# A change to a kernel

A Trainium2 kernel in raw Bass. Each change is traced through the code before it is run; then its result is given, and at the end why.

## The inputs

From the reference program:

~~~python
kernel_name = 'mk_gnn_preln_d4_gnn_r16_1abbb4'
~~~

The reference program's inputs, by name, type and shape:

~~~text
x: float32 [3125, 128]
src: int32 [100000]
dst: int32 [100000]
edge_attr_64: float32 [100000, 64]
edge_weight: float32 [100000]
L0_gnn_W: float32 [3, 128, 128]
L0_gnn_a_src: float32 [3, 128]
L0_gnn_a_dst: float32 [3, 128]
L0_gnn_b: float32 [3, 128]
L1_gnn_mW1: float32 [320, 128]
L1_gnn_mb1: float32 [128]
L1_gnn_mW2: float32 [128, 128]
L1_gnn_mb2: float32 [128]
L1_gnn_mW3: float32 [128, 128]
L1_gnn_mb3: float32 [128]
L1_gnn_uW1: float32 [256, 128]
L1_gnn_ub1: float32 [128]
L1_gnn_uW2: float32 [128, 128]
L1_gnn_ub2: float32 [128]
L1_gnn_gamma: float32 [128]
L1_gnn_beta: float32 [128]
L2_gnn_Wl0: float32 [128, 128]
L2_gnn_bl0: float32 [128]
L2_gnn_Wr0: float32 [128, 128]
L2_gnn_br0: float32 [128]
L2_gnn_att0: float32 [4, 32]
L2_gnn_bias0: float32 [128]
L2_gnn_g0: float32 [128]
L2_gnn_b0: float32 [128]
L2_gnn_Wl1: float32 [128, 128]
L2_gnn_bl1: float32 [128]
L2_gnn_Wr1: float32 [128, 128]
L2_gnn_br1: float32 [128]
L2_gnn_att1: float32 [4, 32]
L2_gnn_bias1: float32 [128]
L2_gnn_g1: float32 [128]
L2_gnn_b1: float32 [128]
L3_gnn_W1: float32 [128, 128]
L3_gnn_b1: float32 [128]
L3_gnn_g1: float32 [128]
L3_gnn_be1: float32 [128]
L3_gnn_W2: float32 [128, 128]
L3_gnn_b2: float32 [128]
L3_gnn_g2: float32 [128]
L3_gnn_be2: float32 [128]
~~~

## The kernel

This version passes the check below. Parts that the changes do not touch are left out, as marked.

~~~python
import concourse.bass as bass
from concourse import mybir
from contextlib import ExitStack, contextmanager
F32 = mybir.dt.float32
I32 = mybir.dt.int32
BF16 = mybir.dt.bfloat16
ALU = mybir.AluOpType
ACT = mybir.ActivationFunctionType
AX = mybir.AxisListType
N = 3125
# ... lines 11 to 34 stand in the diff
def phase(nc, *names):
    sems = [nc.alloc_semaphore(name=f"{n}_{nc.next_id()}") for n in names]
    yield sems
    nc.clear_and_free_semaphores(sems)
    nc.all_engine_barrier()
def buffers(nc, ctx):
    def sb(name, shape, dt=F32):
        return ctx.enter_context(nc.sbuf_tensor(f"{name}_{nc.next_id()}", shape, dt))
    def pb(name, shape, dt=F32):
        return ctx.enter_context(nc.psum_tensor(f"{name}_{nc.next_id()}", shape, dt))
    return sb, pb
def chained(eng, sem):
    count = [0]
    def step(ins):
        count[0] += 1
        ins.then_inc(sem, 1)
        eng.wait_ge(sem, count[0])
        return count[0]
    return step
def wait(eng, sem, value):
    if not isinstance(value, int) or value > 0:
        eng.wait_ge(sem, value)
def group_at(i, r):
    return i + r // RING, r % RING
def pipeline(nc, eng, c, depth, step):
# ... lines 60 to 62 left out
        _, values = nc.values_load_multi_w_load_instructions(
            c.gblk[0:1, bass.ds(g, n)], engines=[eng.engine], min_val=0, max_val=NB - 1,
            skip_runtime_bounds_check_because="the sort counts the blocks that end before a group, NB - 1 at most")
# ... lines 66 to 76 left out
    last = RING * turns + 1
    b = blocks(last, NG - last)
    for s in range(last, NG):
        step(plain(s, b, last))
# ... lines 81 to 270 stand in the diff
                           allow_small_or_imprecise_dtypes=True)
                    g.iota(c.minus_p[:, :], [[0, 1]], base=0, channel_multiplier=-1,
                           allow_small_or_imprecise_dtypes=True)
                    g.memset(c.ones[:, :], 1.0).then_inc(consts, 1)
                    g.memset(c.ident[:, :], 0.0).then_inc(consts, 1)
                    g.wait_ge(consts, 2)
                    g.affine_select(out=c.ident[:, :], in_=c.ident[:, :], compare_op=ALU.not_equal, fill=1.0,
                                    base=0, pattern=[[-1, P]], channel_multiplier=1).then_inc(consts, 1)
                    g.wait_ge(consts, 3)
                    g.tensor_copy(c.identb[:, :], c.ident[:, :])
def normalise(nc, c, x, out, relu=True, scale=None, shift=None, add_to=None, elu=False):
    with ExitStack() as ctx:
        sb, pb = buffers(nc, ctx)
# ... lines 284 to 290 left out
        rows = sb("ln_rows", [BN, 2, D])
# ... lines 292 to 298 left out
                def _(sp):
                    if not plain:
                        sp.dma_start(rows[:, 0, :], scale.partition_broadcast(BN)).then_inc(rows_in, 16)
                        sp.dma_start(rows[:, 1, :], shift.partition_broadcast(BN)).then_inc(rows_in, 16)
# ... lines 303 to 349 left out
        sb, pb = buffers(nc, ctx)
# ... lines 351 to 398 left out
                def _(sp):
                    if table is not None:
                        sp.wait_ge(added, NB)
                        sp.dma_start(table.rearrange("(b p) f -> p b f", p=BN), out[:, :, 0:table_cols]) \
                            .then_inc(stored, 16)
                        sp.wait_ge(stored, 16)
# ... lines 405 to 429 left out
        ins = pe.matmul(ps[0:BN, q * P:(q + 1) * P], c.dlob[:, bass.ds(g, 1), q].to_broadcast([P, BN]), c.identb[:, :],
                        start=True, stop=True)
    return ins
def one_hot(ve, c, out, g, weight=None):
# ... lines 434 to 438 left out
        ins = ve.tensor_scalar(out[:, k, :], c.iota[:, :], c.dlo[:, bass.ds(g, 1), k], weight(k), ALU.is_equal, ALU.mult)
    return ins
GA = 131
GW = 136
PART = 2 * GA
PARTS = 3
def gat_pass(nc, c, table):
    with ExitStack() as ctx:
        sb, pb = buffers(nc, ctx)
        rows = [sb(f"rows{r}", [P, TG, GW]) for r in range(RING)]
        idxb = [sb(f"idxb{r}", [P, TG], I32) for r in range(RING)]
        dist = sb("dist", [BN, GE])
        hott = [sb(f"hott{r}", [BN, GE], BF16) for r in range(RING)]
        pen = [sb(f"pen{k}", [BN, GE]) for k in range(2)]
        hotp = [sb(f"hotp{k}", [P, TG, BN]) for k in range(2)]
        parts = sb("parts", [P, TG, PARTS], BF16)
        srow = sb("srow", [TG * PARTS, P], BF16)
        sel = sb("sel", [TG * PARTS, TG, BN], BF16)
        junk = sb("junk", [BN, GE])
# ... lines 458 to 659 left out
        sb, pb = buffers(nc, ctx)
# ... lines 661 to 668 left out
                def _(sp):
                    sp.dma_start(wx[:, 0:D], w).then_inc(w_in, 16)
                    with nc.allow_non_contiguous_dma("one column"):
                        sp.dma_start(a2[:, 0:1], a_src.rearrange("(f a) -> f a", a=1)).then_inc(w_in, 16)
                        sp.dma_start(a2[:, 1:2], a_dst.rearrange("(f a) -> f a", a=1)).then_inc(w_in, 16)
                @block.tensor
                def _(pe):
                    pe.wait_ge(w_in, 48)
                    pe.transpose(pw[:, :], wx[:, 0:D], c.ident[:, :]).then_inc(w_turned, 1)
                    pe.wait_ge(w_out, 1)
                    pe.matmul(pa[:, :], wt[:, :], a2[:, :], start=True, stop=True).then_inc(wa, 1)
# ... lines 680 to 690 left out
        parts = c.rows[:, :, :].bitcast(BF16)
# ... lines 692 to 705 left out
                def _(sp):
                    sp.wait_ge(split, 1)
                    sp.dma_start(table.rearrange("(b p) f -> p b f", p=BN), c.rows[:, :, :]).then_inc(stored, 16)
                    sp.wait_ge(stored, 16)
def gat_norm(nc, c, bias, out, add_to=None):
    with ExitStack() as ctx:
        sb, pb = buffers(nc, ctx)
# ... lines 713 to 719 left out
        ps = [pb(f"ps_bn{k}", [BN, D]) for k in range(2)]
        with phase(nc, "v", "b_in", "z_ready", "mean_ready", "centred", "squared", "var_ready", "std_ready") as \
                (v, b_in, z_ready, mean_ready, centred, squared, var_ready, std_ready):
            with nc.Block() as block:
                @block.sync
                def _(sp):
                    sp.dma_start(bias_r[:, 0, :], bias.partition_broadcast(BN)).then_inc(b_in, 16)
                @block.vector
                def _(ve):
# ... lines 729 to 734 left out
                    ve.tensor_tensor(z[:, :, :], z[:, :, :], bias_r[:, :, :].to_broadcast(full), ALU.add).then_inc(z_ready, 1)
                    ve.wait_ge(mean_ready, 1)
                    step(ve.tensor_scalar(mean[:, 0, :], ps[0][:, :], 1.0 / N, None, ALU.mult))
                    ve.tensor_tensor(z[:, :, :], z[:, :, :], mean[:, :, :].to_broadcast(full), ALU.subtract).then_inc(centred, 1)
# ... lines 739 to 746 left out
                def _(act):
                    act.wait_ge(centred, 1)
                    act.activation(sq[:, :, :], z[:, :, :], ACT.Square).then_inc(squared, 1)
                    act.wait_ge(var_ready, 1)
                    act.activation(std[:, 0, :], ps[1][:, :], ACT.Sqrt, bias=eps[:, 0:1], scale=1.0 / N).then_inc(std_ready, 1)
                @block.tensor
                def _(pe):
# ... lines 754 to 760 stand in the diff
        with nc.Block() as block:
            @block.sync
            def _(sp):
                for dst, src in pairs:
                    sp.dma_start(dst, src).then_inc(loaded, 16)
                sp.wait_ge(loaded, 16 * len(pairs))
MA = D + 2
def mlp_pass(nc, c, table, recs, w1, b1, w2, b2):
    with ExitStack() as ctx:
        sb, pb = buffers(nc, ctx)
        rows = [sb(f"rows{r}", [P, TG, D]) for r in range(RING)]
        feat = [sb(f"feat{r}", [P, TG, EF]) for r in range(RING)]
        idxb = [sb(f"idxb{r}", [P, TG], I32) for r in range(RING)]
        hot = [sb(f"hot{r}", [P, TG, BN]) for r in range(RING)]
        dist = sb("dist", [BN, GE])
        hott = [sb(f"hott{k}", [BN, GE], BF16) for k in range(2)]
# ... lines 777 to 783 left out
        b2r = sb("b2r", [P, 1, D])
        ps_tgt = pb("ps_tgt", [P, 512])
        ps_featt = pb("ps_featt", [P, 512])
# ... lines 787 to 793 stand in the diff
                (idx_ready, in0, in1, in2, in3, in4, in5, in6, in7, feat0, feat1, feat2, feat3, feat4, feat5, feat6, feat7, w_in, ones_set,
                 hot_ready, tgt_ready, dist_ready, hott_ready, featt_ready, featt_out,
                 sum1, gelu1, sum2, biased, wcol, gelu2, agg_done, acc_done, begun):
            rows_in, feat_in = (in0, in1, in2, in3, in4, in5, in6, in7), (feat0, feat1, feat2, feat3, feat4, feat5, feat6, feat7)
            with nc.Block() as block:
                @block.gpsimd
                def _(g):
                    gather_rows(g, table, rows, idxb, idx_ready, rows_in, agg_done, begun)
                @block.sync
                def _(sp):
                    sp.dma_start(w1c[:, :], w1[2 * D:2 * D + EF, :]).then_inc(w_in, 16)
                    sp.dma_start(w2s[:, :], w2).then_inc(w_in, 16)
                    with nc.allow_non_contiguous_dma("one column"):
                        sp.dma_start(b1c[:, :], b1.rearrange("(f a) -> f a", a=1)).then_inc(w_in, 16)
                    sp.dma_start(b2r[:, 0, :], b2.partition_broadcast(P)).then_inc(w_in, 16)
                    def load(i, r):
                        wait(sp, featt_ready, RING * i + r - RING + 1)
                        sp.dma_start(feat[r][:, :, :], rv[:, bass.ds(RING * i + r, 1), :, 0:EF] if not isinstance(i, int)
                                     else rv[:, RING * i + r, :, 0:EF]).then_inc(feat_in[r], 16)
# ... lines 813 to 820 left out
                def _(pe):
                    pe.wait_ge(w_in, 64)
                    pe.wait_ge(ones_set, 2)
                    def step(stages):
                        last, mid, first = stages
# ... lines 826 to 931 left out
def gatv2_pass(nc, c, table, att):
    with ExitStack() as ctx:
        sb, pb = buffers(nc, ctx)
        SC = TG * HEADS
        CUT = SC + HEADS
        rows = [sb(f"rows{r}", [P, TG, D]) for r in range(RING)]
        idxb = [sb(f"idxb{r}", [P, TG], I32) for r in range(RING)]
        hot = [sb(f"hot{r}", [P, TG, BN]) for r in range(RING)]
        hott = [sb(f"hott{r}", [BN, GE], BF16) for r in range(RING)]
# ... lines 941 to 945 left out
        parts = [sb(f"parts{k}", [P, P], BF16) for k in range(2)]
# ... lines 947 to 949 left out
        junk = [sb(f"junk{k}", [BN, GE]) for k in range(2)]
# ... lines 951 to 990 left out
                def _(sp):
                    with nc.allow_non_contiguous_dma("one column"):
                        sp.dma_start(attc[:, :], att.rearrange("h (f a) -> (h f) a", a=1)).then_inc(w_in, 16)
# ... lines 994 to 1221 left out
def gcn_pass(nc, c, table):
    with ExitStack() as ctx:
        sb, pb = buffers(nc, ctx)
        rows = [sb(f"rows{r}", [P, TG, D]) for r in range(RING)]
        idxb = [sb(f"idxb{r}", [P, TG], I32) for r in range(RING)]
        hot = [sb(f"hot{k}", [P, TG, BN]) for k in range(2)]
        ps_acc = [pb(f"ps_acc{k}", [BN, 512]) for k in range(2)]
        with phase(nc, "idx_ready", "in0", "in1", "in2", "in3", "in4", "in5", "in6", "in7", "hot_ready", "agg_done", "acc_done", "begun") as \
                (idx_ready, in0, in1, in2, in3, in4, in5, in6, in7, hot_ready, agg_done, acc_done, begun):
            rows_in = (in0, in1, in2, in3, in4, in5, in6, in7)
            with nc.Block() as block:
                @block.gpsimd
                def _(g):
                    gather_rows(g, table, rows, idxb, idx_ready, rows_in, agg_done, begun)
                @block.scalar
                def _(act):
                    first_idx(act, c, idxb, idx_ready)
                    def step(stages):
                        if stages[0]:
                            next_idx(act, c, idxb, idx_ready, rows_in, *stages[0][0:2])
                    pipeline(nc, act, None, 2, step)
                @block.vector
                def _(ve):
                    def step(stages):
                        last, first = stages
# ... lines 1247 to 1251 left out
                        if last:
# ... lines 1253 to 1256 left out
                            ve.tensor_tensor(c.acc[:, bass.ds(b, 1), 0:D], c.acc[:, bass.ds(b, 1), 0:D],
                                             ps_acc[k][:, 0:D].unsqueeze(1), ALU.add).then_inc(acc_done, 1)
                    pipeline(nc, ve, c, 2, step)
                @block.tensor
                def _(pe):
                    def step(stages):
                        if stages[0]:
                            i, r, _ = stages[0]
                            g, k = RING * i + r, r % 2
                            pe.wait_ge(rows_in[r], (i + 1) * (16 * TG))
                            pe.wait_ge(hot_ready, g + 1)
# ... lines 1268 to 1279 left out
def vector_steps(nc, build):
    with phase(nc, "v") as (v,):
        with nc.Block() as block:
            @block.vector
            def _(ve):
                build(ve, chained(ve, v))
def gnn_kernel(nc, a, out):
# ... lines 1287 to 1295 stand in the diff
        c.x = sb("x", full)
        c.h = sb("h", full)
        c.idx = sb("idx", [P, NG + RING, TG], I32)
        c.dlo = sb("dlo", [P, NG, TG])
        c.dlob = sb("dlob", [P, NG, TG], BF16)
        c.wgt = sb("wgt", [P, NG, TG])
        c.gblk = sb("gblk", [1, NG], I32)
        c.iota = sb("iota", [P, BN])
        c.ident = sb("ident", [P, P])
        c.identb = sb("identb", [P, P], BF16)
        c.minus_p = sb("minus_p", [P, 1])
        c.ones = sb("ones_pp", [P, P])
        c.acc = sb("acc", [BN, NB, GW])
# ... lines 1309 to 1317 stand in the diff
            for l in range(3):
                gat_tables(nc, c, c.h, a["L0_gnn_W"][l], a["L0_gnn_a_src"][l], a["L0_gnn_a_dst"][l], gat_tab)
                gat_pass(nc, c, gat_tab)
                gat_norm(nc, c, a["L0_gnn_b"][l], c.h, add_to=c.x if l == 2 else None)
        normalise(nc, c, c.x, c.h)
        with ExitStack() as layer:
# ... lines 1324 to 1329 left out
            add = lb("add", full)
            cnt = lb("cnt", [BN, 2, NB])
# ... lines 1332 to 1338 left out
            def before(ve, step):
# ... lines 1340 to 1395 left out
        with ExitStack() as layer:
# ... lines 1397 to 1407 left out
                    def _(ve):
                        step = chained(ve, v)
                        step(ve.tensor_scalar(has[:, :], c.deg[:, :], 0.0, None, ALU.is_gt))
                        ve.tensor_scalar(dinv[:, :], c.deg[:, :], 1e-12, None, ALU.max).then_inc(deg_ready, 1)
                        ve.wait_ge(root_ready, 1)
                        step(ve.reciprocal(dinv[:, :], dinv[:, :]))
                        step(ve.tensor_tensor(dinv[:, :], dinv[:, :], has[:, :], ALU.mult))
                    @block.scalar
                    def _(act):
                        act.wait_ge(deg_ready, 1)
                        act.activation(dinv[:, :], dinv[:, :], ACT.Sqrt).then_inc(root_ready, 1)
            for l in range(2):
# ... lines 1420 to 1426 left out
                vector_steps(nc, after)
                n = str(l + 1)
                normalise(nc, c, c.other, c.h, scale=a["L3_gnn_g" + n], shift=a["L3_gnn_be" + n],
                          add_to=c.x if l == 1 else None)
        with phase(nc, "stored") as (stored,):
# ... lines 1432 to 1439 stand in the diff
    from concourse import mybir as _mybir
    from concourse.bass_utils import run_bass_kernel_spmd as _run
    nc = _bacc.Bacc("TRN2", target_bir_lowering=False, num_devices=1)
# ... lines 1443 to 1451 left out
~~~

## The check

Each version is built for the chip and then run in the instruction-level simulator with its race detector on. The run must end, and the outputs must be finite and agree with the reference within bounds. A version can fail by a data race, a semaphore race, a deadlock, NaN or inf, wrong values, a read of memory that it has not written, or a refusal by the build. The simulator fills memory that was never written with NaN and refuses most reads of bytes that still belong to an earlier tile.

## Change 1, to the kernel above

~~~diff
--- before.py
+++ after.py
@@ -11,24 +11,29 @@
 E = 100000
 D = 128
 P = 128
-BN = 125
-NB = N // BN
+BN = 128
+NB = (N + BN - 1) // BN
+NODES = NB * BN
+REST = N - (NB - 1) * BN
+CELLS = NB
 TG = 4
 GE = TG * P
 NG = (E + NB * (GE - 1)) // GE
 SLOTS = NG * GE
-EP = 125
-EC = E // EP
+ET = 784
+LT = E - (P - 1) * ET
+HT = 16
+SEG = 7
 EF = 64
 META = 4
 REC = EF + META
 SC_T = 8
-LD_G = 11
 RING = 8
 HEADS = 4
 HD = D // HEADS
 EPS = 1e-5
 BIG = float(2 ** 100)
+OUTSIDE = -1048576.0
 class Chip:
     pass
 @contextmanager
@@ -81,190 +86,336 @@
 def sort_edges(nc, c, src, dst, w, ea, recs):
     with ExitStack() as ctx:
         sb, pb = buffers(nc, ctx)
-        FR = SLOTS // P // 8
+        vals = sb("vals", [P, ET, 2], BF16)
+        meta = sb("meta", [P, ET, META])
+        iota32 = sb("iota32", [P, 32], BF16)
+        before = sb("before", [CELLS, ET + 1, NB])
+        base = sb("base", [CELLS, NB])
+        gend = sb("gend", [CELLS, NB])
+        count_cells(nc, c, src, dst, w, recs, vals, meta, iota32, before, base, gend)
+        scatter_records(nc, c, ea, recs, vals, meta, iota32, before, base, gend)
+def edge_pieces(load, flat, tile):
+    head = flat[0:(P - 1) * ET].rearrange("(p t) -> p t", p=P - 1)
+    load(tile[0:112, :], head[0:112, :])
+    load(tile[112:P - 1, :], head[112:P - 1, :])
+    load(tile[P - 1:P, 0:LT], flat[(P - 1) * ET:E].rearrange("(p t) -> p t", p=1))
+def count_cells(nc, c, src, dst, w, recs, vals, meta, iota32, before, base, gend):
+    with ExitStack() as ctx:
+        sb, pb = buffers(nc, ctx)
+        FR = SLOTS // P // 16
         blank = sb("blank", [P, FR, REC])
-        dst_i = sb("dst_i", [EP, EC], I32)
-        src_i = sb("src_i", [EP, EC], I32)
-        w_f = sb("w_f", [EP, EC])
-        dst_f = sb("dst_f", [EP, EC])
-        blk = sb("blk", [EP, EC])
-        off = sb("off_by", [EP, EC])
-        oh = sb("oh", [EP, EC])
-        ones = sb("ones", [EP, EC])
-        scan = sb("scan", [EP, EC])
-        rank = sb("rank", [EP, EC])
-        tmp_i = sb("tmp_i", [EP, EC], I32)
-        pos = sb("pos", [EP, EC], I32)
-        meta = sb("meta", [EP, EC, META])
-        bid = sb("bid", [EP, NB])
-        upper = sb("upper", [EP, EP])
-        tot = sb("tot", [EP, NB])
-        cnt = sb("cnt", [EP, NB])
-        fl = sb("fl", [EP, NB])
-        fl_i = sb("fl_i", [EP, NB], I32)
-        gt = sb("gt", [EP, NB])
-        gend = sb("gend", [EP, NB])
-        base = sb("base", [EP, NB])
+        dst_i = sb("dst_i", [P, ET], I32)
+        src_i = sb("src_i", [P, ET], I32)
+        w_f = sb("w_f", [P, ET])
+        blk_i = sb("blk_i", [P, ET], I32)
+        low_i = sb("low_i", [P, ET], I32)
+        blk_f = sb("blk_f", [P, ET])
+        ones = sb("ones", [CELLS, SEG * HT])
+        upper = sb("upper", [CELLS, CELLS])
+        hot = [sb(f"hot{k}", [P, HT, 2, 32], BF16) for k in range(2)]
+        cnt = sb("cnt", [CELLS, NB])
+        cnt_i = sb("cnt_i", [CELLS, NB], I32)
+        fl = sb("fl", [CELLS, NB])
+        ps_h = [pb(f"ps_h{k}", [CELLS, 512]) for k in range(2)]
+        ps_b = pb("ps_b", [CELLS, 2, NB])
+        with phase(nc, "edges_in", "src_in", "w_in", "blanked", "blank_set", "consts", "cleared", "v", "vals_ready",
+                   "hot_ready", "counted", "counts_out", "tot_ready", "cnt_ready") as \
+                (edges_in, src_in, w_in, blanked, blank_set, consts, cleared, v, vals_ready,
+                 hot_ready, counted, counts_out, tot_ready, cnt_ready):
+            with nc.Block() as block:
+                @block.sync
+                def _(sp):
+                    sp.wait_ge(cleared, 3)
+                    edge_pieces(lambda to, of: sp.dma_start(to, of).then_inc(edges_in, 16), dst, dst_i)
+                    edge_pieces(lambda to, of: sp.dma_start(to, of).then_inc(src_in, 16), src, src_i)
+                    edge_pieces(lambda to, of: sp.dma_start(to, of).then_inc(w_in, 16), w, w_f)
+                    sp.wait_ge(blank_set, 4)
+                    for k in range(16):
+                        rows = P * FR
+                        sp.dma_start(recs[k * rows:(k + 1) * rows, :].rearrange("(p a) f -> p a f", p=P),
+                                     blank[:, :, :]).then_inc(blanked, 16)
+                    sp.wait_ge(blanked, 16 * 16)
+                @block.gpsimd
+                def _(g):
+                    g.iota(iota32[:, :], [[1, 32]], base=0, channel_multiplier=0,
+                           allow_small_or_imprecise_dtypes=True).then_inc(consts, 1)
+                    g.memset(ones[:, :], 1.0).then_inc(consts, 1)
+                    g.memset(upper[:, :], 1.0).then_inc(consts, 1)
+                    g.wait_ge(consts, 3)
+                    g.affine_select(out=upper[:, :], in_=upper[:, :], compare_op=ALU.is_gt, fill=0.0,
+                                    base=0, pattern=[[1, CELLS]], channel_multiplier=-1).then_inc(consts, 1)
+                    g.memset(blank[:, :, :], 0.0).then_inc(blank_set, 1)
+                    g.wait_ge(blank_set, 1)
+                    g.memset(blank[:, :, EF + 1:EF + 2], -1.0).then_inc(blank_set, 1)
+                    g.memset(blank[:, :, EF + 3:EF + 4], OUTSIDE).then_inc(blank_set, 1)
+                    g.memset(before[:, 0:1, :], 0.0).then_inc(blank_set, 1)
+                @block.vector
+                def _(ve):
+                    step = chained(ve, v)
+                    ve.memset(dst_i[:, :], 1 << 20).then_inc(cleared, 1)
+                    ve.memset(src_i[:, :], 1 << 20).then_inc(cleared, 1)
+                    ve.memset(w_f[:, :], 0.0).then_inc(cleared, 1)
+                    ve.wait_ge(edges_in, 48)
+                    step(ve.tensor_scalar(blk_i[:, :], dst_i[:, :], 7, None, ALU.arith_shift_right))
+                    ve.tensor_copy(vals[:, :, 1], blk_i[:, :])
+                    step(ve.tensor_copy(blk_f[:, :], blk_i[:, :]))
+                    ve.wait_ge(src_in, 48)
+                    step(ve.tensor_scalar(low_i[:, :], src_i[:, :], 7, None, ALU.arith_shift_right))
+                    step(ve.tensor_copy(vals[:, :, 0], low_i[:, :]))
+                    ve.wait_ge(consts, 4)
+                    ve.wait_ge(blank_set, 4)
+                    def seen(q):
+                        ve.wait_ge(counts_out, SEG * (q + 1))
+                        for b in range(NB):
+                            if q:
+                                start = before[:, q * SEG * HT, b:b + 1]
+                                ve.wait_ge(v, before_seg)
+                            span = before[:, q * SEG * HT + 1:(q + 1) * SEG * HT + 1, b]
+                            ins = ve.tensor_tensor_scan(span, ones[:, :], span, start if q else 0.0, ALU.mult, ALU.add)
+                        return step(ins)
+                    before_seg = 0
+                    for n in range(ET // HT):
+                        wait(ve, counted, n - 1)
+                        ve.tensor_tensor(hot[n % 2][:, :, :, :].rearrange("p t a j -> p (t a) j"),
+                                         iota32[:, :].unsqueeze(1).to_broadcast([P, 2 * HT, 32]),
+                                         vals[:, n * HT:(n + 1) * HT, :].rearrange("p t a -> p (t a)").unsqueeze(2)
+                                         .to_broadcast([P, 2 * HT, 32]), ALU.is_equal).then_inc(hot_ready, 1)
+                        if n % SEG == SEG - 1 and n > SEG:
+                            before_seg = seen(n // SEG - 1)
+                    before_seg = seen(ET // HT // SEG - 1)
+                    ve.tensor_copy(cnt[:, :], before[:, ET, :]).then_inc(tot_ready, 1)
+                    ve.wait_ge(w_in, 48)
+                    ve.tensor_copy(meta[:, :, 2], w_f[:, :])
+                    ve.wait_ge(cnt_ready, 1)
+                    step(ve.tensor_scalar(cnt_i[:, :], ps_b[:, 1, :], float(GE - 1), None, ALU.add))
+                    step(ve.tensor_scalar(cnt_i[:, :], cnt_i[:, :], 9, None, ALU.arith_shift_right))
+                    step(ve.tensor_copy(fl[:, :], cnt_i[:, :]))
+                    step(ve.tensor_tensor_scan(gend[:, :], ones[:, 0:NB], fl[:, :], 0.0, ALU.mult, ALU.add))
+                    step(ve.tensor_tensor(base[:, :], gend[:, :], fl[:, :], ALU.subtract))
+                    step(ve.scalar_tensor_tensor(base[:, :], base[:, :], float(GE), ps_b[:, 0, :], ALU.mult, ALU.add))
+                    step(ve.tensor_copy(c.base[:, :], base[:, :]))
+                    step(ve.tensor_copy(c.tot[:, :], cnt[:, :]))
+                    step(ve.tensor_copy(meta[:, :, 0], src_i[:, :]))
+                    step(ve.scalar_tensor_tensor(meta[:, :, 3], blk_f[:, :], float(NODES), meta[:, :, 0], ALU.mult, ALU.add))
+                    step(ve.tensor_scalar(low_i[:, :], dst_i[:, :], P - 1, None, ALU.bitwise_and))
+                    step(ve.tensor_copy(meta[:, :, 1], low_i[:, :]))
+                @block.tensor
+                def _(pe):
+                    for n in range(ET // HT):
+                        pe.wait_ge(hot_ready, n + 1)
+                        wait(pe, counts_out, n - 1)
+                        for t in range(HT):
+                            ins = pe.matmul(ps_h[n % 2][:, t * NB:(t + 1) * NB], hot[n % 2][:, t, 0, 0:CELLS],
+                                            hot[n % 2][:, t, 1, 0:NB], start=True, stop=True)
+                        ins.then_inc(counted, 1)
+                    pe.wait_ge(consts, 4)
+                    pe.wait_ge(tot_ready, 1)
+                    pe.matmul(ps_b[:, 0, :], upper[:, :], cnt[:, :], start=True, stop=True)
+                    pe.matmul(ps_b[:, 1, :], ones[:, 0:CELLS], cnt[:, :], start=True, stop=True).then_inc(cnt_ready, 1)
+                @block.scalar
+                def _(act):
+                    for n in range(ET // HT):
+                        act.wait_ge(counted, n + 1)
+                        act.activation(before[:, 1 + n * HT:1 + (n + 1) * HT, :].rearrange("p t b -> p (t b)"),
+                                       ps_h[n % 2][:, 0:HT * NB], ACT.Copy).then_inc(counts_out, 1)
+def scatter_records(nc, c, ea, recs, vals, meta, iota32, before, base, gend):
+    BATCHES = ET // SC_T
+    with ExitStack() as ctx:
+        sb, pb = buffers(nc, ctx)
+        hot = [sb(f"hot{k}", [P, SC_T, 2, 32], BF16) for k in range(2)]
+        hott = [sb(f"hott{k}", [64, SC_T * P]) for k in range(2)]
+        lower = sb("lower", [P, P])
+        identb = sb("identb", [P, P], BF16)
+        junk = sb("junk", [P, SC_T, P])
+        rank = [sb(f"rank{k}", [P, SC_T]) for k in range(2)]
+        own = sb("own", [P, SC_T, NB])
+        prior = [sb(f"prior{k}", [P, SC_T]) for k in range(2)]
+        recb = [sb(f"recb{k}", [P, SC_T, REC]) for k in range(2)]
+        idxb = [sb(f"idxb{k}", [P, SC_T], I32) for k in range(2)]
         gid = sb("gid", [1, NG])
         gsum = sb("gsum", [1, NG])
-        recb = [sb(f"recb{k}", [EP, SC_T, REC]) for k in range(2)]
-        idxb = [sb(f"idxb{k}", [EP, SC_T], I32) for k in range(2)]
-        ps = pb("ps_cnt", [EP, 2, NB])
-        with phase(nc, "edges_in", "blanked", "blank_set", "consts", "v", "bin_hot", "bin_tot", "bin_scan",
-                   "bin_rank", "tot_ready", "cnt_ready", "pos_ready", "ea_in0", "ea_in1", "meta_in",
-                   "idx_in", "scattered0", "scattered1", "begun") as \
-                (edges_in, blanked, blank_set, consts, v, bin_hot, bin_tot, bin_scan, bin_rank, tot_ready,
-                 cnt_ready, pos_ready, ea_in0, ea_in1, meta_in, idx_in, scattered0, scattered1, begun):
+        ps_t = [pb(f"ps_t{k}", [64, SC_T * P], BF16) for k in range(2)]
+        ps_g = [pb(f"ps_g{k}", [P, SC_T, P]) for k in range(2)]
+        ps_p = [pb(f"ps_p{k}", [P, SC_T, 64]) for k in range(2)]
+        head = ea[0:(P - 1) * ET, :].rearrange("(p t) f -> p t f", p=P - 1)
+        tail = ea[(P - 1) * ET:E, :].rearrange("(p t) f -> p t f", p=1)
+        with phase(nc, "consts", "hot_ready", "turned", "hott_out", "same_ready", "prior_ready", "ranked", "owned", "prior_out",
+                   "idx_ready", "ea_in0", "ea_in1", "meta_in", "scattered0", "scattered1", "v", "begun") as \
+                (consts, hot_ready, turned, hott_out, same_ready, prior_ready, ranked, owned, prior_out,
+                 idx_ready, ea_in0, ea_in1, meta_in, scattered0, scattered1, v, begun):
             ea_in, scattered = (ea_in0, ea_in1), (scattered0, scattered1)
             with nc.Block() as block:
                 @block.sync
                 def _(sp):
-                    sp.dma_start(dst_i[:, :], dst.rearrange("(p t) -> p t", p=EP)).then_inc(edges_in, 16)
-                    sp.dma_start(src_i[:, :], src.rearrange("(p t) -> p t", p=EP)).then_inc(edges_in, 16)
-                    sp.dma_start(w_f[:, :], w.rearrange("(p t) -> p t", p=EP)).then_inc(edges_in, 16)
-                    ea_v = ea.rearrange("(p t) f -> p t f", p=EP)
-                    sp.wait_ge(blank_set, 2)
-                    for k in range(8):
-                        rows = P * FR
-                        sp.dma_start(recs[k * rows:(k + 1) * rows, :].rearrange("(p a) f -> p a f", p=P),
-                                     blank[:, :, :]).then_inc(blanked, 16)
-                    with sp.Fori(0, EC // SC_T // 2) as i:
+                    def load(i, k, last):
+                        n = 2 * i + k
+                        sp.wait_ge(scattered[k], i * (16 * SC_T))
+                        at = bass.ds(n * SC_T, SC_T)
+                        sp.dma_start(recb[k][0:112, :, 0:EF], head[0:112, at, :]).then_inc(ea_in[k], 16)
+                        sp.dma_start(recb[k][112:P - 1, :, 0:EF], head[112:P - 1, at, :]).then_inc(ea_in[k], 16)
+                        if last:
+                            sp.dma_start(recb[k][P - 1:P, :, 0:EF], tail[:, at, :]).then_inc(ea_in[k], 16)
+                    with sp.Fori(0, LT // SC_T // 2) as i:
                         for k in range(2):
-                            sp.wait_ge(scattered[k], i * (16 * SC_T))
-                            sp.dma_start(recb[k][:, :, 0:EF], ea_v[:, bass.ds((2 * i + k) * SC_T, SC_T), :]) \
-                                .then_inc(ea_in[k], 16)
+                            load(i, k, True)
+                    with sp.Fori(LT // SC_T // 2, BATCHES // 2) as i:
+                        for k in range(2):
+                            load(i, k, False)
                 @block.gpsimd
                 def _(g):
-                    g.memset(blank[:, :, :], 0.0).then_inc(blank_set, 1)
-                    g.wait_ge(blank_set, 1)
-                    g.memset(blank[:, :, EF + 1:EF + 2], -1.0).then_inc(blank_set, 1)
-                    g.memset(upper[:, :], 1.0).then_inc(consts, 1)
-                    g.memset(ones[:, :], 1.0).then_inc(consts, 1)
-                    g.iota(bid[:, :], [[1, NB]], base=0, channel_multiplier=0,
-                           allow_small_or_imprecise_dtypes=True).then_inc(consts, 1)
+                    g.memset(lower[:, :], 1.0).then_inc(consts, 1)
+                    g.memset(identb[:, :], 0.0).then_inc(consts, 1)
                     g.iota(gid[:, :], [[1, NG]], base=0, channel_multiplier=0,
                            allow_small_or_imprecise_dtypes=True).then_inc(consts, 1)
-                    g.wait_ge(consts, 4)
-                    g.affine_select(out=upper[:, :], in_=upper[:, :], compare_op=ALU.is_gt, fill=0.0,
-                                    base=0, pattern=[[1, EP]], channel_multiplier=-1).then_inc(consts, 1)
-                    g.wait_ge(blanked, 16 * 8)
-                    with g.Fori(0, EC // SC_T // 2) as i:
+                    g.wait_ge(consts, 3)
+                    g.affine_select(out=lower[:, :], in_=lower[:, :], compare_op=ALU.is_gt, fill=0.0,
+                                    base=0, pattern=[[-1, P]], channel_multiplier=1).then_inc(consts, 1)
+                    g.affine_select(out=identb[:, :], in_=identb[:, :], compare_op=ALU.not_equal, fill=1.0,
+                                    base=0, pattern=[[-1, P]], channel_multiplier=1).then_inc(consts, 1)
+                    def scatter(i, k, rows, loads):
+                        n = 2 * i + k
+                        g.wait_ge(ea_in[k], loads)
+                        g.wait_ge(meta_in, n + 1)
+                        g.wait_ge(idx_ready, n + 1)
+                        g.sem_inc(begun, 1)
+                        for t in range(SC_T):
+                            g.indirect_dma_start(
+                                out=recs[:, :], out_offset=bass.IndirectOffsetOnAxis(ap=idxb[k][0:rows, t:t + 1], axis=0),
+                                in_=recb[k][0:rows, t, :], in_offset=None).then_inc(scattered[k], 16)
+                    with g.Fori(0, LT // SC_T // 2) as i:
                         for k in range(2):
-                            g.wait_ge(ea_in[k], (i + 1) * 16)
-                            g.wait_ge(meta_in, 2 * i + k + 1)
-                            g.wait_ge(idx_in, 2 * i + k + 1)
-                            g.sem_inc(begun, 1)
-                            for t in range(SC_T):
-                                g.indirect_dma_start(
-                                    out=recs[:, :], out_offset=bass.IndirectOffsetOnAxis(ap=idxb[k][:, t:t + 1], axis=0),
-                                    in_=recb[k][:, t, :], in_offset=None).then_inc(scattered[k], 16)
+                            scatter(i, k, P, (i + 1) * 48)
+                    with g.Fori(LT // SC_T // 2, BATCHES // 2) as i:
+                        for k in range(2):
+                            scatter(i, k, P - 1, i * 32 + (32 + 16 * (LT // SC_T // 2)))
                     for k in range(2):
-                        g.wait_ge(scattered[k], (EC // SC_T // 2) * 16 * SC_T)
+                        g.wait_ge(scattered[k], (BATCHES // 2) * 16 * SC_T)
                 @block.tensor
                 def _(pe):
                     pe.wait_ge(consts, 5)
-                    pe.wait_ge(tot_ready, 1)
-                    pe.matmul(ps[:, 0, :], upper[:, :], tot[:, :], start=True, stop=True)
-                    pe.matmul(ps[:, 1, :], ones[:, 0:EP], tot[:, :], start=True, stop=True).then_inc(cnt_ready, 1)
+                    with pe.Fori(0, BATCHES // 2) as i:
+                        for k in range(2):
+                            n = 2 * i + k
+                            pe.wait_ge(hot_ready, n + 1)
+                            pe.sem_inc(begun, 1)
+                            for t in range(SC_T):
+                                ins = pe.transpose(ps_t[k][:, t * P:(t + 1) * P],
+                                                   hot[k][:, t, :, :].rearrange("p a j -> p (a j)"), identb[:, :])
+                            ins.then_inc(turned, 1)
+                            pe.wait_ge(hott_out, n + 1)
+                            pe.wait_ge(prior_out, n)
+                            for t in range(SC_T):
+                                cols = hott[k][:, t * P:(t + 1) * P]
+                                ins = pe.matmul(ps_g[k][:, t, :], cols, cols, start=True, stop=True)
+                            ins.then_inc(same_ready, 1)
+                            for t in range(SC_T):
+                                cols = hott[k][0:CELLS, t * P:(t + 1) * P]
+                                pe.matmul(ps_p[k][:, t, 0:NB], cols, before[:, bass.ds(n * SC_T + t, 1), :]
+                                          .rearrange("p a b -> p (a b)"), start=True, stop=False)
+                                ins = pe.matmul(ps_p[k][:, t, 0:NB], cols, base[:, :], start=False, stop=True)
+                            ins.then_inc(prior_ready, 1)
+                @block.scalar
+                def _(act):
+                    with act.Fori(0, BATCHES // 2) as i:
+                        for k in range(2):
+                            n = 2 * i + k
+                            act.wait_ge(turned, n + 1)
+                            act.activation(hott[k][:, :], ps_t[k][:, :], ACT.Copy).then_inc(hott_out, 1)
+                            act.wait_ge(scattered[k], i * (16 * SC_T))
+                            act.activation(recb[k][:, :, EF:REC], meta[:, bass.ds(n * SC_T, SC_T), :],
+                                           ACT.Copy).then_inc(meta_in, 1)
                 @block.vector
                 def _(ve):
+                    ve.wait_ge(consts, 5)
+                    def mark(n, k):
+                        ve.wait_ge(prior_ready, n - 1)
+                        ve.tensor_tensor(hot[k][:, :, :, :].rearrange("p t a j -> p (t a) j"),
+                                         iota32[:, :].unsqueeze(1).to_broadcast([P, 2 * SC_T, 32]),
+                                         vals[:, bass.ds(n * SC_T, SC_T), :].rearrange("p t a -> p (t a)").unsqueeze(2)
+                                         .to_broadcast([P, 2 * SC_T, 32]), ALU.is_equal).then_inc(hot_ready, 1)
+                    def place(i, k):
+                        n = 2 * i + k
+                        ve.wait_ge(same_ready, n + 1)
+                        for t in range(SC_T):
+                            ins = ve.scalar_tensor_tensor(junk[:, t, :], ps_g[k][:, t, :], 2.0, lower[:, :], ALU.is_equal,
+                                                          ALU.mult, accum_out=rank[k][:, t:t + 1])
+                        ins.then_inc(ranked, 1)
+                        ve.wait_ge(prior_ready, n + 1)
+                        ve.tensor_tensor(own[:, :, :], ps_p[k][:, :, 0:NB], hot[k][:, :, 1, 0:NB], ALU.mult) \
+                            .then_inc(owned, 1)
+                        ve.wait_ge(owned, n + 1)
+                        ve.tensor_reduce(prior[k][:, :], own[:, :, :], AX.X, ALU.add).then_inc(prior_out, 1)
+                        ve.wait_ge(prior_out, n + 1)
+                        ve.wait_ge(ranked, n + 1)
+                        ve.wait_ge(scattered[k], i * (16 * SC_T))
+                        ve.tensor_tensor(idxb[k][:, :], prior[k][:, :], rank[k][:, :], ALU.add).then_inc(idx_ready, 1)
+                    for k in range(2):
+                        ve.tensor_tensor(hot[k][:, :, :, :].rearrange("p t a j -> p (t a) j"),
+                                         iota32[:, :].unsqueeze(1).to_broadcast([P, 2 * SC_T, 32]),
+                                         vals[:, k * SC_T:(k + 1) * SC_T, :].rearrange("p t a -> p (t a)").unsqueeze(2)
+                                         .to_broadcast([P, 2 * SC_T, 32]), ALU.is_equal).then_inc(hot_ready, 1)
+                    with ve.Fori(0, BATCHES // 2 - 1) as i:
+                        for k in range(2):
+                            place(i, k)
+                            mark(2 * i + k + 2, k)
+                    for k in range(2):
+                        place(BATCHES // 2 - 1, k)
                     step = chained(ve, v)
-                    ve.wait_ge(edges_in, 48)
-                    step(ve.tensor_copy(dst_f[:, :], dst_i[:, :]))
-                    step(ve.tensor_scalar(blk[:, :], dst_f[:, :], 1.0 / BN, None, ALU.mult))
-                    step(ve.tensor_copy(tmp_i[:, :], blk[:, :]))
-                    step(ve.tensor_copy(blk[:, :], tmp_i[:, :]))
-                    step(ve.scalar_tensor_tensor(off[:, :], blk[:, :], -float(BN), dst_f[:, :], ALU.mult, ALU.add))
-                    step(ve.scalar_tensor_tensor(blk[:, :], off[:, :], 0.0, blk[:, :], ALU.is_lt, ALU.subtract))
-                    step(ve.tensor_scalar(blk[:, :], blk[:, :], -1.0, None, ALU.mult))
-                    step(ve.scalar_tensor_tensor(off[:, :], blk[:, :], -float(BN), dst_f[:, :], ALU.mult, ALU.add))
-                    step(ve.scalar_tensor_tensor(blk[:, :], off[:, :], float(BN), blk[:, :], ALU.is_ge, ALU.add))
-                    step(ve.scalar_tensor_tensor(meta[:, :, 1], blk[:, :], -float(BN), dst_f[:, :], ALU.mult, ALU.add))
-                    step(ve.tensor_copy(meta[:, :, 0], src_i[:, :]))
-                    step(ve.tensor_copy(meta[:, :, 2], w_f[:, :]))
-                    step(ve.memset(meta[:, :, 3], 0.0))
-                    ve.wait_ge(consts, 5)
-                    with ve.Fori(0, NB) as b:
-                        ve.wait_ge(bin_tot, b)
-                        ve.tensor_scalar(oh[:, :], blk[:, :], bid[:, bass.ds(b, 1)], None, ALU.is_equal) \
-                            .then_inc(bin_hot, 1)
-                        ve.wait_ge(bin_hot, b + 1)
-                        ve.tensor_reduce(tot[:, bass.ds(b, 1)], oh[:, :], AX.X, ALU.add).then_inc(bin_tot, 1)
-                    ve.wait_ge(bin_tot, NB)
-                    ve.memset(gsum[:, :], 0.0).then_inc(tot_ready, 1)
-                    ve.wait_ge(tot_ready, 1)
-                    ve.wait_ge(cnt_ready, 1)
-                    step(ve.tensor_scalar(cnt[:, :], ps[:, 1, :], float(GE - 1), 1.0 / GE, ALU.add, ALU.mult))
-                    step(ve.tensor_copy(fl_i[:, :], cnt[:, :]))
-                    step(ve.tensor_copy(fl[:, :], fl_i[:, :]))
-                    step(ve.tensor_tensor(gt[:, :], fl[:, :], cnt[:, :], ALU.is_gt))
-                    step(ve.tensor_tensor(fl[:, :], fl[:, :], gt[:, :], ALU.subtract))
-                    step(ve.tensor_tensor_scan(gend[:, :], ones[:, 0:NB], fl[:, :], 0.0, ALU.mult, ALU.add))
-                    step(ve.tensor_tensor(base[:, :], gend[:, :], fl[:, :], ALU.subtract))
-                    step(ve.scalar_tensor_tensor(base[:, :], base[:, :], float(GE), ps[:, 0, :], ALU.mult, ALU.add))
-                    with ve.Fori(0, NB) as b:
-                        ve.wait_ge(bin_rank, b)
-                        ve.tensor_scalar(oh[:, :], blk[:, :], bid[:, bass.ds(b, 1)], None, ALU.is_equal) \
-                            .then_inc(bin_hot, 1)
-                        ve.wait_ge(bin_hot, b + (NB + 1))
-                        ve.tensor_tensor_scan(scan[:, :], ones[:, :], oh[:, :], base[:, bass.ds(b, 1)],
-                                              ALU.mult, ALU.add).then_inc(bin_scan, 1)
-                        ve.wait_ge(bin_scan, b + 1)
-                        ve.sem_inc(begun, 1)
-                        ve.copy_predicated(rank[:, :], oh[:, :].bitcast(I32), scan[:, :]).then_inc(bin_rank, 1)
-                    ve.wait_ge(bin_rank, NB)
-                    ve.tensor_scalar(pos[:, :], rank[:, :], -1.0, None, ALU.add).then_inc(pos_ready, 1)
+                    step(ve.memset(gsum[:, :], 0.0))
                     for b in range(NB - 1):
                         step(ve.scalar_tensor_tensor(gsum[:, :], gid[:, :], gend[0:1, b:b + 1], gsum[:, :],
                                                      ALU.is_ge, ALU.add))
                     step(ve.tensor_copy(c.gblk[:, :], gsum[:, :]))
-                @block.scalar
-                def _(act):
-                    act.wait_ge(pos_ready, 1)
-                    with act.Fori(0, EC // SC_T // 2) as i:
-                        for k in range(2):
-                            act.wait_ge(scattered[k], i * (16 * SC_T))
-                            act.activation(recb[k][:, :, EF:REC], meta[:, bass.ds((2 * i + k) * SC_T, SC_T), :],
-                                           ACT.Copy).then_inc(meta_in, 1)
-                            act.activation(idxb[k][:, :], pos[:, bass.ds((2 * i + k) * SC_T, SC_T)],
-                                           ACT.Copy).then_inc(idx_in, 1)
 def load_meta(nc, c, recs):
+    WHOLE = NG * TG // P
+    parts = [P] * WHOLE + [NG * TG - WHOLE * P]
     with ExitStack() as ctx:
         sb, pb = buffers(nc, ctx)
-        rb = [sb(f"rb{k}", [P, LD_G, TG, REC]) for k in range(2)]
-        rv = recs.rearrange("(g p k) f -> p g (k f)", p=P, k=TG)
-        with phase(nc, "rows_in0", "rows_in1", "src_out", "dst_out", "w_out", "consts") as \
-                (in0, in1, src_out, dst_out, w_out, consts):
+        rb = [sb(f"rb{k}", [P, P, REC]) for k in range(2)]
+        mt = [sb(f"mt{k}", [P, 3, P]) for k in range(2)]
+        ps = [pb(f"ps_mt{k}", [P, 3, 512]) for k in range(2)]
+        rv = recs.rearrange("(c p) f -> c (p f)", p=P)
+        with phase(nc, "rows_in0", "rows_in1", "picked", "turned", "src_out", "dst_out", "consts") as \
+                (in0, in1, picked, turned, src_out, dst_out, consts):
             rows_in = (in0, in1)
             with nc.Block() as block:
                 @block.sync
                 def _(sp):
-                    with sp.Fori(0, NG // LD_G // 2) as i:
-                        for k in range(2):
-                            if k == 0:
-                                sp.wait_ge(src_out, 2 * i)
-                                sp.wait_ge(dst_out, 2 * i)
-                                sp.wait_ge(w_out, 2 * i)
-                            sp.dma_start(rb[k][:, :, :, :].rearrange("p g k f -> p g (k f)"),
-                                         rv[:, bass.ds((2 * i + k) * LD_G, LD_G), :]).then_inc(rows_in[k], 16)
-                @block.scalar
-                def _(act):
-                    with act.Fori(0, NG // LD_G // 2) as i:
-                        for k in range(2):
-                            act.wait_ge(rows_in[k], (i + 1) * 16)
-                            act.activation(c.idx[:, bass.ds((2 * i + k) * LD_G, LD_G), :], rb[k][:, :, :, EF],
-                                           ACT.Copy).then_inc(src_out, 1)
+                    for n, rows in enumerate(parts):
+                        wait(sp, picked, 3 * (n - 1))
+                        sp.dma_start(rb[n % 2][0:rows, :, :].rearrange("c p f -> c (p f)"), rv[n * P:n * P + rows, :]) \
+                            .then_inc(rows_in[n % 2], 16)
                 @block.vector
                 def _(ve):
                     ve.memset(c.idx[:, NG:NG + RING, :], 0)
-                    with ve.Fori(0, NG // LD_G // 2) as i:
-                        for k in range(2):
-                            ve.wait_ge(rows_in[k], (i + 1) * 16)
-                            ve.tensor_copy(c.dlo[:, bass.ds((2 * i + k) * LD_G, LD_G), :], rb[k][:, :, :, EF + 1]) \
-                                .then_inc(dst_out, 1)
-                            ve.tensor_copy(c.dlob[:, bass.ds((2 * i + k) * LD_G, LD_G), :], rb[k][:, :, :, EF + 1])
-                            ve.tensor_copy(c.wgt[:, bass.ds((2 * i + k) * LD_G, LD_G), :], rb[k][:, :, :, EF + 2]) \
-                                .then_inc(w_out, 1)
+                    for n, rows in enumerate(parts):
+                        ve.wait_ge(rows_in[n % 2], (n // 2 + 1) * 16)
+                        wait(ve, turned, n - 1)
+                        for m in range(3):
+                            ve.tensor_copy(mt[n % 2][0:rows, m, :], rb[n % 2][0:rows, :, EF + m]).then_inc(picked, 1)
+                        ve.wait_ge(turned, n + 1)
+                        cols = c.dlo[:, :, :].rearrange("p g k -> p (g k)")[:, n * P:n * P + rows]
+                        ve.tensor_copy(cols, ps[n % 2][:, 1, 0:rows])
+                        colsb = c.dlob[:, :, :].rearrange("p g k -> p (g k)")[:, n * P:n * P + rows]
+                        ve.tensor_copy(colsb, ps[n % 2][:, 1, 0:rows]).then_inc(dst_out, 1)
+                @block.scalar
+                def _(act):
+                    for n, rows in enumerate(parts):
+                        act.wait_ge(turned, n + 1)
+                        cols = c.idx[:, :, :].rearrange("p g k -> p (g k)")[:, n * P:n * P + rows]
+                        act.activation(cols, ps[n % 2][:, 0, 0:rows], ACT.Copy)
+                        wcols = c.wgt[:, :, :].rearrange("p g k -> p (g k)")[:, n * P:n * P + rows]
+                        act.activation(wcols, ps[n % 2][:, 2, 0:rows], ACT.Copy).then_inc(src_out, 1)
+                @block.tensor
+                def _(pe):
+                    pe.wait_ge(consts, 3)
+                    for n, rows in enumerate(parts):
+                        pe.wait_ge(picked, 3 * (n + 1))
+                        wait(pe, src_out, n - 1)
+                        wait(pe, dst_out, n - 1)
+                        for m in range(3):
+                            ins = pe.transpose(ps[n % 2][:, m, 0:rows], mt[n % 2][0:rows, m, :], c.ident[0:rows, 0:rows])
+                        ins.then_inc(turned, 1)
                 @block.gpsimd
                 def _(g):
                     g.iota(c.iota[:, :], [[1, BN]], base=0, channel_multiplier=0,
@@ -754,7 +905,8 @@
                     for k, (x, ready, done) in enumerate(((z, z_ready, mean_ready), (sq, squared, var_ready))):
                         pe.wait_ge(ready, 1)
                         for b in range(NB):
-                            ins = pe.matmul(ps[k][:, :], c.ones[0:BN, 0:BN], x[:, b, :], start=b == 0, stop=b == NB - 1)
+                            rows = BN if b < NB - 1 else REST
+                            ins = pe.matmul(ps[k][:, :], c.ones[0:rows, 0:BN], x[0:rows, b, :], start=b == 0, stop=b == NB - 1)
                         ins.then_inc(done, 1)
 def load_rows(nc, pairs):
     with phase(nc, "loaded") as (loaded,):
@@ -787,7 +939,7 @@
         ps_1 = [pb(f"ps_1{k}", [D, 512]) for k in range(2)]
         ps_2 = [pb(f"ps_2{k}", [P, TG, D]) for k in range(2)]
         ps_acc = [pb(f"ps_acc{k}", [BN, 512]) for k in range(2)]
-        rv = recs.rearrange("(g p k) f -> p g k f", p=P, k=TG)
+        rv = recs.rearrange("(g k p) f -> p g k f", p=P, k=TG)
         with phase(nc, "idx_ready", "in0", "in1", "in2", "in3", "in4", "in5", "in6", "in7", "feat0", "feat1", "feat2", "feat3", "feat4", "feat5", "feat6", "feat7", "w_in", "ones_set",
                    "hot_ready", "tgt_ready", "dist_ready", "hott_ready", "featt_ready", "featt_out",
                    "sum1", "gelu1", "sum2", "biased", "wcol", "gelu2", "agg_done", "acc_done", "begun") as \
@@ -1287,9 +1439,10 @@
     c = Chip()
     dram = lambda name, rows, cols: nc.dram_tensor(name, (rows, cols), F32, kind="Internal").ap()
     recs = dram("records", SLOTS, REC)
-    gat_tab = dram("gat_table", N, GW)
-    src_tab = dram("source_table", N, D)
-    nodes = lambda ap: ap.rearrange("(b p) f -> p b f", p=BN)
+    gat_tab = dram("gat_table", NODES, GW)
+    src_tab = dram("source_table", NODES, D)
+    whole = lambda ap: ap[0:N - REST, :].rearrange("(b p) f -> p b f", p=BN)
+    rest = lambda ap: ap[N - REST:N, :]
     full = [BN, NB, D]
     with ExitStack() as ctx:
         sb, pb = buffers(nc, ctx)
@@ -1309,9 +1462,12 @@
         c.st = sb("st", [BN, NB, 2])
         c.deg = sb("deg", [BN, NB])
         c.other = sb("other", full)
+        c.base = sb("base", [CELLS, NB])
+        c.tot = sb("tot", [CELLS, NB])
         sort_edges(nc, c, a["src"], a["dst"], a["edge_weight"], a["edge_attr_64"], recs)
         load_meta(nc, c, recs)
-        load_rows(nc, [(c.x[:, :, :], nodes(a["x"]))])
+        vector_steps(nc, lambda ve, step: step(ve.memset(c.x[:, NB - 1, :], 0.0)))
+        load_rows(nc, [(c.x[:, 0:NB - 1, :], whole(a["x"])), (c.x[0:REST, NB - 1, :], rest(a["x"]))])
         normalise(nc, c, c.x, c.h)
         with ExitStack() as layer:
             c.rows = buffers(nc, layer)[0]("rows", [BN, NB, GW])
@@ -1432,8 +1588,9 @@
             with nc.Block() as block:
                 @block.sync
                 def _(sp):
-                    sp.dma_start(nodes(out), c.x[:, :, :]).then_inc(stored, 16)
-                    sp.wait_ge(stored, 16)
+                    sp.dma_start(whole(out), c.x[:, 0:NB - 1, :]).then_inc(stored, 16)
+                    sp.dma_start(rest(out), c.x[0:REST, NB - 1, :]).then_inc(stored, 16)
+                    sp.wait_ge(stored, 32)
 def kernel(**inputs):
     import numpy as _np
     import concourse.bacc as _bacc
~~~

### Trace

1. Hunks in order.
- Constants: BN=128, NB=25, NODES=3200, REST=53, NG=112775//512=220, SLOTS=112640, LT=100000−99568=432, FR=55.
- `count_cells`: `vals`, `meta`, `before`, `hot`, `ps_h`, `ps_b`; semaphores `cleared`, `hot_ready`, `counted`, `counts_out`.
- `scatter_records`: `ps_t`, `ps_g`, `ps_p`, `hott`, `rank`, `prior`, `recb`, `idxb`; BATCHES=98.
- `load_meta`: `rb`, `mt`, `ps`, PE transposes.
- `gat_norm`: last block cut to REST rows.
- `mlp_pass`: `rv` becomes `(g k p)`.
- `gnn_kernel`: tables of NODES rows, `whole`/`rest`, memset of the last block, two stores.

2. PSUM space. `count_cells`: two banks of `ps_h` plus 200 B of `ps_b`. `scatter_records`: `ps_t` 2×2048 B, `ps_g` 2×4096 B, `ps_p` 2×2048 B, together 16384 B, exactly 8 banks, each tensor a whole number of banks. `load_meta`: 2×6144 B = 6 banks. All three fit.

3. SBUF space. The printed persistent tensors total about 67.6 kB. `sort_edges` adds 94444 B (`before` 78500, `meta` 12544, `vals` 3136, small ones 264). `count_cells` adds 38720 B (`blank` 14960, six [P,784] tiles 18816, `hot` 4096, small ones 848). The sum is about 200.8 kB against roughly 213 kB usable. `scatter_records` adds about 22 kB instead; `rb` takes 69632 B after `before` is freed. The margin at the peak is about 12 kB.

4. Edge loads. Is partition 127 beyond column 432 read unwritten? The three memsets increment `cleared`, and `sp.wait_ge(cleared, 3)` precedes the loads. Each tensor takes three DMAs on its own semaphore, awaited at the full 48. Padding gives 2^20>>7 = 8192, exact in bf16 and unequal to any iota value 0..31, so its one-hot is zero. The copy into `vals[:, :, 1]` carries no increment; three `step` waits on later instructions of the same FIFO queue lie before its first reader.

5. Counting loop, 49 trips. At n=2 the vector engine waits `counted`≥1 before rewriting `hot[0]`, and PE waits `counts_out`≥1 before rewriting `ps_h[0]`. At n=48 both thresholds are 47, batch 46, the same slot. Sixteen single matmuls fill columns 0..399 of one bank with nothing accumulating. ACT writes `before[:, 1+16n : 17+16n]`.
`seen(q)` runs at n=13 (q=0), 20, …, 48 (q=5), then q=6 after the loop. It waits `counts_out`≥7(q+1): 7 for q=0, 49 for q=6, both reachable since `hot_ready` for those batches is already issued. Its span lies below what ACT is still writing. The seed `before[:, 112q, b]` is the last element of the previous span, covered by `ve.wait_ge(v, before_seg)`. Row 0 is zeroed under `blank_set`≥4. So `before[:, t]` is the exclusive count.

6. Bases. `upper[p,j]` keeps j>p, so `ps_b[:,0]` is the prefix over source cells; `ps_b[:,1]` is the block total. (total+511)>>9 is the group count, and `base` = first group×512 + prefix. Reads of `ps_b` follow `cnt_ready`; the Trainium skill, page "PSUM — Partial Sum Buffer", states that matmuls complete in program order, so one increment covers both. All four `meta` columns are written; column 3 reads column 0 after a `step`. `sp.wait_ge(blanked, 256)` and the phase barrier precede the scatters.

7. Scatter pipeline, slot reuse for batch n against n−2.
- `ps_t[k]`: PE already waited `hott_out`≥n in trip n−1.
- `hott[k]`: ACT waits `turned`≥n+1, and those transposes follow the matmuls of n−2 in PE order.
- `ps_g[k]`, `ps_p[k]`: `pe.wait_ge(prior_out, n)`; before that reduce the vector engine had waited `ranked` and `owned` of n−2.
- `hot[k]`: `mark` follows `place`, which waited `prior_ready` and `owned`.
- `rank[k]`, `prior[k]`: read by the `idxb` add; the waits of `place(n−1)` on later vector instructions intervene.
- `recb[k]`, `idxb[k]`: SP, ACT and the vector engine each wait `scattered[k]`≥128i, and the next scatter needs all three.
Each reuse has its line.

8. Accumulation in `ps_p`. Each t issues start=True then start=False on columns 64t..64t+24 before the next t starts. A later start clears bits only of finished groups, whose data stays. `own` takes one PSUM input; GpSimd and the DMAs touch no PSUM. The bf16 transposes write runs of 128 elements at 256-byte offsets, whole aligned words.

9. Counts. First loop: i=0..26, three loads, 48(i+1). Second loop: after trip i the total is 1296+32(i−26) = 32i+464, and the code has 32+16×27 = 464. At i=27 this is 1328, at i=48 it is 2000. From column 432 only 127 rows scatter, so stale `recb` row 127 is never read. `hot_ready` reaches 2+96 = 98, as PE needs. A cycle? PE(n) needs `prior_out` of n−1, which needs PE(n−1) and what the vector engine waited for before it, `scattered` of lower batches included; ACT increments `hott_out` before it waits on `scattered`. Every chain points to lower n.

10. Position. `ps_g`=2 marks the same source cell and block; `lower[p,j]` keeps j<p. Position = base + earlier tiles + earlier partitions, unique per edge, provided `accum_out` sums along the row; the page "VectorE: DVE Perf Modes" of the Trainium skill names the accumulator output without giving its operator.

11. `load_meta`. 880 rows give six parts of 128 and one of 112. `rb[0]` at n=2 waits `picked`≥3, the three picks of batch 0. `mt` waits `turned`≥n−1; `ps` waits `src_out` and `dst_out`≥n−1. Do ACT and the vector engine collide? ACT reads m=0 and m=2, the vector engine m=1; the 512-column pitch puts each in its own bank. `c.ident` is final at `consts`=3, which PE awaits. ACT's columns end at 879; the memset starts at 880. Slot = 128c+p with c=4g+k equals 512g+128k+p, matching the new `(g k p)`.

12. Padded nodes 3125..3199. `c.x` block 24 is zeroed, a barrier follows, and 53 rows load. The batch statistics use `rows = REST` and 1/N; the store skips the padding and waits 32. These nodes receive no edges. The printed GCN lines guard that with `max(deg, 1e-12)` and `has`. The GAT divisions are left out, as is any further use of the removed `nodes`.

13. Weighing. No printed line yields a certain fault. The possible ones, in order: a build refusal over the many register-offset operands in the PE loop or the exactly full PSUM; NaN from edgeless padded nodes in unprinted divisions; a detector report on an unincremented copy. The riskiest new access is PE rewriting `ps_g[k]` and `ps_p[k]` while the vector engine works on the other slot, closed by `pe.wait_ge(prior_out, n)`. The version is expected to pass.

Verdict before the run: it passes the check (chance of passing: 66 in 100).

### Result

The version passed the check. It also gave the right result on a Trainium2 chip.

## Why change 1 passed

A near version failed with a data race:

~~~text
RaceCondition: Single-core race (core 0)
WRITE(junk_1649) without proper synchronization with prior op WRITE(junk_1649) which is DVE instruction #249, but this WRITE is only synchronized with DVE instructions through #247.
[cut]
~~~

From that version to this one:

~~~diff
--- before.py
+++ after.py
@@ -227,5 +227,5 @@
         lower = sb("lower", [P, P])
         identb = sb("identb", [P, P], BF16)
-        junk = sb("junk", [P, P])
+        junk = sb("junk", [P, SC_T, P])
         rank = [sb(f"rank{k}", [P, SC_T]) for k in range(2)]
         own = sb("own", [P, SC_T, NB])
@@ -338,5 +338,5 @@
                         ve.wait_ge(same_ready, n + 1)
                         for t in range(SC_T):
-                            ins = ve.scalar_tensor_tensor(junk[:, :], ps_g[k][:, t, :], 2.0, lower[:, :], ALU.is_equal,
+                            ins = ve.scalar_tensor_tensor(junk[:, t, :], ps_g[k][:, t, :], 2.0, lower[:, :], ALU.is_equal,
                                                           ALU.mult, accum_out=rank[k][:, t:t + 1])
                         ins.then_inc(ranked, 1)
@@ -374,5 +374,5 @@
         rb = [sb(f"rb{k}", [P, P, REC]) for k in range(2)]
         mt = [sb(f"mt{k}", [P, 3, P]) for k in range(2)]
-        ps = [pb(f"ps_mt{k}", [P, 3, P]) for k in range(2)]
+        ps = [pb(f"ps_mt{k}", [P, 3, 512]) for k in range(2)]
         rv = recs.rearrange("(c p) f -> c (p f)", p=P)
         with phase(nc, "rows_in0", "rows_in1", "picked", "turned", "src_out", "dst_out", "consts") as \
~~~

The tightest place is `place` in `scatter_records`, where eight `scalar_tensor_tensor` instructions run back to back on the vector engine. Only the last carries `ins.then_inc(ranked, 1)`, and no wait stands between them.

The near version gave all eight the output `junk[:, :]` of a `[P, P]` tile. The message reports a `WRITE(junk_1649)` not synchronized with the prior write, DVE instruction #249, being covered only through #247. This loop holds the only writes of that tile, and the wait on `ranked` covers earlier batches, so the pair is two `t` of one batch. The third hunk, the 512-column pitch of `ps` in `load_meta`, does not touch `junk` and is not what the message reports.

The rule comes from the message: two vector-engine writes of the same bytes need a wait or an explicit drain between them even on one engine's queue. It holds for an output that is never read, as `junk` is here. Whether the shared `junk` would harm a chip run is not run.

This version allocates `junk = sb("junk", [P, SC_T, P])` and writes `junk[:, t, :]`. The eight writes of a batch therefore touch disjoint 512-byte slices of each partition.

Slice t is written again in the next batch. `ve.wait_ge(ranked, n + 1)` stands before that rewrite in the same `place` and waits on the last instruction of the batch, which closes the reuse.

The version passed the check and gave the right result on a Trainium2 chip.

The trace in hindsight. Steps 7 to 9 carried the forecast: slot reuse and the counts 464, 1328, 2000 and 98 recount.

The trace missed the real risk. `junk` appears in no step, step 7's list of reuses omits it, and step 13 ranks `ps_g[k]` and `ps_p[k]` riskiest.

Step 4 closes the unincremented copy into `vals[:, :, 1]` on later same-queue waits. Step 10 rests on a guess that `accum_out` sums, and step 12 on left-out GAT divisions. Step 3's total recounts, but it covers only the sort and `load_meta`, not the later passes with their unprinted tensors.

The result settles these doubts, along with the full eight PSUM banks and the register-offset PE operands.

To carry over. When a change adds a loop of vector instructions that share a throwaway main output for the sake of `accum_out`, check that the back-to-back writes go to disjoint slices. Check also that a wait on the batch's last instruction precedes the next rewrite.
